# A change to a kernel

A Trainium2 kernel in raw Bass. Each change is traced through the code before it is run; then its result is given, and at the end why.

## The inputs

From the reference program:

~~~python
kernel_name = 'mk_decoder_preln_d1_seqx_r8_1f55f2'
~~~

The reference program's inputs, by name, type and shape:

~~~text
x: float32 [4, 256, 256]
ctx_512: float32 [4, 1601, 64]
L0_attn_wq: float32 [2048, 256]
L0_attn_wk: float32 [512, 256]
L0_attn_wv: float32 [512, 256]
L0_attn_wo: float32 [256, 2048]
L0_xattn_Wq: float32 [256, 256]
L0_xattn_Wkv_expand: float32 [512, 64]
L0_xattn_Wout: float32 [256, 256]
L0_ffn_w_gate: float32 [256, 1024]
L0_ffn_w_up: float32 [256, 1024]
L0_ffn_w_down: float32 [1024, 256]
~~~

## The kernel

This version passes the check below. Parts that the changes do not touch are left out, as marked.

~~~python
from contextlib import ExitStack
import numpy as np
import concourse.bass as bass
from concourse import mybir
ALU = mybir.AluOpType
# ... lines 6 to 11 stand in the diff
KT = D // P
TT = S // P
H, KV, HD = 32, 8, 64
R = H // KV
HALF = HD // 2
WIN = 32
QB = 32
NQB = S // QB
WK = QB + WIN
PAIRS = KV // 2
GROUPS = KV // 4
QG = GROUPS * R
RG = QG + GROUPS
XH, XD, L = 16, 16, 64
HG = XH * XD // P
# ... lines 27 to 32 stand in the diff
EPS = 1e-5
# ... lines 34 to 47 stand in the diff
        n = NEXT_USES.index(name)
        return n % NM, n // NM
    last = isinstance(b, int) and b == B - 1
    n = (LAST_USES if last else USES).index(name)
    before = len([m for m in range(len(NEXT_USES)) if m % NM == n % NM])
    per = len([m for m in range(len(USES)) if m % NM == n % NM])
# ... lines 54 to 57 left out
def build(nc, x, ctxT, wqk, wv, wo, xwq, xwk, xwv, xwo, wgu, wd, trig, masks, ident, rowmask, out):
    es = ExitStack()
    with es:
        def sb(name, shape, dt=F32):
            return es.enter_context(nc.sbuf_tensor(name, shape, dt))
        def sem(name):
            return es.enter_context(nc.semaphore(name))
        wqk_sb = sb("wqk_sb", [P, KT, RG, 2, P])
        wv_sb = sb("wv_sb", [P, KT, KV * HD])
        wo_sb = sb("wo_sb", [P, PAIRS, R, D])
        xwq_sb = sb("xwq_sb", [P, KT, D])
# ... lines 69 to 75 stand in the diff
        mask_f = sb("mask_f", [P, 2 * WK + P])
        ident_sb = sb("ident_sb", [P, P])
# ... lines 78 to 95 stand in the diff
        total = sb("total", [P, ND, 8])
        inv = sb("inv", [P, ND, 8])
        pT = sb("pT", [P, 2, 512])
        ctx_sb = sb("ctx_sb", [L, S])
        k2T = sb("k2T", [P, HG, S])
# ... lines 101 to 110 stand in the diff
        s_ident = sem("s_ident")
        s_trig = sem("s_trig")
        s_masks = sem("s_masks")
# ... lines 114 to 121 stand in the diff
        s_zero = sem("s_zero")
        s_cbf = sem("s_cbf")
# ... lines 124 to 127 left out
        s_var = sem("s_var")
        s_rstd = sem("s_rstd")
# ... lines 130 to 135 stand in the diff
        s_exp = sem("s_exp")
        s_sum = sem("s_sum")
        s_inv = sem("s_inv")
        s_norm = sem("s_norm")
# ... lines 140 to 146 left out
        s_mag = sem("s_mag")
        s_beats = sem("s_beats")
# ... lines 149 to 152 left out
        def bank(name, b):
            k, _ = ring_use(name, b)
            return ps[:, BANK_M + k, :]
        def half_banks(name, b):
            return bank(name, b).rearrange("p (t n) -> p t n", t=2)
        def wait_filled(eng, name, b):
            k, n = ring_use(name, b)
            eng.wait_ge(s_filled[k], n + 1)
# ... lines 161 to 172 stand in the diff
            def load_x(b):
                return x[b].rearrange("(t p) d -> p t d", p=P)
            sp.dma_start(x_ln[:], load_x(0)).then_inc(s_xln, 16)
            sp.dma_start(ident_sb[:], ident).then_inc(s_ident, 16)
            for g in (QG, QG + 1):
                sp.dma_start(wqk_sb[:, :, g], wqk[:, :, g]).then_inc(s_wk, 16)
            sp.dma_start(trig_sb[:], trig).then_inc(s_trig, 16)
            sp.dma_start(wv_sb[:], wv).then_inc(s_wv, 16)
            for g in range(0, QG, 2):
                sp.dma_start(wqk_sb[:, :, g:g + 2], wqk[:, :, g:g + 2]).then_inc(s_wq, 16)
            sp.dma_start(mask_f[:], masks).then_inc(s_masks, 16)
            sp.dma_start(rowmask_sb[:], rowmask).then_inc(s_masks, 16)
            sp.dma_start(xwk_sb[:], xwk).then_inc(s_xw, 16)
            sp.dma_start(xwv_sb[:], xwv).then_inc(s_xw, 16)
            sp.dma_start(ctx_sb[:], ctxT[0]).then_inc(s_ctx, 16)
            sp.dma_start(x_res[:], load_x(0)).then_inc(s_xres, 16)
# ... lines 189 to 202 stand in the diff
                    sp.wait_ge(s_out, 16 * (b + 1))
                    sp.dma_start(x_res[:], load_x(b + 1)).then_inc(s_xres, 16)
            sp.wait_ge(s_out, 16 * B)
        @block.tensor
        def _(pe):
            def claim(name, b):
# ... lines 209 to 221 stand in the diff
                claim(name, b)
                o = half_banks(name, b)
                for half in range(2):
                    for k in range(KT):
                        mm = pe.matmul(o[:, half, :], wqk_sb[:, k, g, half, :], xnT[:, 0, k, :],
                                       start=(k == 0), stop=(k == KT - 1))
                mm.then_inc(filled(name, b), 1)
            def v_tile(name, b, t):
                claim(name, b)
                for k in range(KT):
                    mm = pe.matmul(bank(name, b), xnT[:, 0, k, t * P:(t + 1) * P], wv_sb[:, k, :],
                                   start=(k == 0), stop=(k == KT - 1))
                mm.then_inc(filled(name, b), 1)
            def unit_scores(b, i):
# ... lines 236 to 255 left out
                else:
                    j = i - NQB
                    if j == 0:
                        wait_drained(pe, "xq", b)
# ... lines 260 to 268 left out
                    mm = pe.matmul(o, q2T[:, h0 // HPT, tile * P:(tile + 1) * P],
                                   k2d[:, h0 // HPT, h0 % HPT:h0 % HPT + n, 0:(tile + 1) * P],
                                   start=False, stop=True, skip_group_check=True)
                mm.then_inc(s_score, 1)
            def unit_transpose(b, i):
                u = UNITS * b + i
                pe.wait_ge(s_norm, u + 1)
                if not (isinstance(b, int) and u < 2):
                    pe.wait_ge(s_pT, u - 1)
                for c in range(4):
                    mm = pe.transpose(ps[:, BANK_PT + i % 2, c * P:(c + 1) * P],
                                      prob[:, i % ND, c * P:(c + 1) * P], ident_sb[:])
                mm.then_inc(s_tr, 1)
            def unit_values(b, i):
                u = UNITS * b + i
                pe.wait_ge(s_pT, u + 1)
# ... lines 285 to 292 stand in the diff
                        pe.wait_ge(s_oT, NQB * b + i)
                    for p in range(PAIRS):
                        mm = pe.matmul(ps[:, BANK_O, p * P:(p + 1) * P], vb[:, i, p, :], pT_i[:, p, :],
                                       start=True, stop=True)
# ... lines 297 to 303 stand in the diff
                    for pair in range(2 - tile):
                        quad = (h0 + 2 * pair) % HPT // 2
                        o = ps[32 * quad:32 * quad + 32, BANK_O, :].rearrange("p (g s) -> p g s", g=HG)
                        n = 0
                        for h in range(2):
                            for kt in range(tile + 1):
                                c = (2 * pair + h) if tile == 0 else 2 * h + kt
                                mm = pe.matmul(o[:, h0 // HPT, tile * P:(tile + 1) * P],
# ... lines 312 to 314 left out
                mm.then_inc(s_av, 1)
            def window_out(b, t):
                if t == 0:
                    claim("wo", b)
                pe.wait_ge(s_oT, NQB * b + NQB // TT * (t + 1))
                n = 0
                for p in range(PAIRS):
                    for r in range(R):
                        mm = pe.matmul(half_banks("wo", b)[:, t, :], qs[:, p, t * P:(t + 1) * P, r],
                                       wo_sb[:, p, r, :], start=(n == 0), stop=(n == H // 2 - 1))
# ... lines 325 to 332 stand in the diff
                                   start=True, stop=True)
                mm.then_inc(filled("xk", b), 1)
                claim("xv", b)
                for t in range(TT):
                    mm = pe.matmul(half_banks("xv", b)[:, t, :], ctx_sb[:, t * P:(t + 1) * P], xwv_sb[:],
                                   start=True, stop=True)
                mm.then_inc(filled("xv", b), 1)
            def cross_q(b):
                claim("xq", b)
                wait_drained(pe, "ln2", b)
                for g in range(HG):
                    for k in range(KT):
                        mm = pe.matmul(half_banks("xq", b)[:, g, :], xwq_sb[:, k, g * P:(g + 1) * P],
                                       xnT[:, 1, k, :], start=(k == 0), stop=(k == KT - 1))
                mm.then_inc(filled("xq", b), 1)
            def cross_out(b):
                claim("out", b)
                pe.wait_ge(s_o2T, b + 1)
                for t in range(TT):
                    for g in range(HG):
                        mm = pe.matmul(half_banks("out", b)[:, t, :], o2T[:, g, t * P:(t + 1) * P],
                                       xwo_sb[:, g, :], start=(g == 0), stop=(g == HG - 1))
                mm.then_inc(filled("out", b), 1)
            def gate_up(b, c, j):
                for w, name in enumerate(("gate", "up")):
# ... lines 358 to 366 stand in the diff
                    claim("down", b)
                for j in range(4):
                    pe.wait_ge(s_kept, 4 * (FC * b + c) + j + 1)
                    for t in range(TT):
                        mm = pe.matmul(half_banks("down", b)[:, t, :], hidden[:, c, j, t * P:(t + 1) * P],
                                       wd_sb[:, c * 4 + j, :], start=(c == 0 and t == 0 and j == 0),
                                       stop=(c == FC - 1 and j == 3), skip_group_check=True)
                if c == FC - 1:
                    mm.then_inc(filled("down", b), 1)
            def batch(b, more):
# ... lines 377 to 386 stand in the diff
                        wait_drained(pe, "ln1", b)
                        rope_group("k0", b, QG)
                    if i == 9:
# ... lines 390 to 407 stand in the diff
                    if LAG_T <= i < XU + LAG_T:
                        unit_transpose(b, NQB + i - LAG_T)
                    if i in X_FILL and more:
# ... lines 411 to 431 stand in the diff
            rope_group("k1", None, QG + 1)
            pe.wait_ge(s_wv, 16)
            v_tile("v0", None, 0)
            v_tile("v1", None, 1)
            pe.wait_ge(s_wq, 16 * (QG // 2))
            for g in range(QG):
                rope_group(f"q{g}", None, g)
            pe.wait_ge(s_cbf, 2)
# ... lines 440 to 452 stand in the diff
                dve.wait_ge(s_stats, n)
                for t in range(TT):
                    ins = dve.bn_aggr(moments[:, which, t, :], stats[:, which, t, :])
                ins.then_inc(s_mom, 1)
                dve.wait_ge(s_mom, n)
# ... lines 458 to 465 stand in the diff
                wait_filled(dve, name, b)
                if n > 2:
                    dve.wait_ge(s_addP, pool_sums(n - 2))
# ... lines 469 to 477 stand in the diff
                cos, sin = rope[:, ring, 0], rope[:, ring, 1]
                if g < QG:
                    G, r = g // R, g % R
                    for up in range(2):
                        rows = slice(64 * up, 64 * up + 64)
                        ins = dve.tensor_tensor(qs[64:128, 2 * G + up, :, r], cos[rows, 1, :], sin[rows, 0, :],
                                                ALU.add)
                else:
                    G = g - QG
                    for i in range(4):
                        rows = slice(32 * i, 32 * i + 32)
                        to = 64 + 32 * (i % 2)
                        ins = dve.tensor_tensor(kd[to:to + 32, 2 * G + i // 2, i % 2, WIN:], cos[rows, 1, :],
                                                sin[rows, 0, :], ALU.add)
                ins.then_inc(s_addV, 1)
            def unit_shape(i):
                return dict(g=8 if i < NQB else (4 if i - NQB < XU0 else 2))
            def unit_max(b, i):
                u = UNITS * b + i
                g = unit_shape(i)["g"]
                src = ps[:, BANK_S + i % 2, :].rearrange("p (g k) -> p g k", g=g)
                dve.wait_ge(s_score, u + 1)
                if i >= NQB:
                    dve.tensor_reduce(mx[:, i % ND, 0:g], src, AX.X, ALU.max, negate=True).then_inc(s_max, 1)
                    return
                dve.tensor_reduce(mx[:, i % ND, 0:g], src, AX.X, ALU.max).then_inc(s_max, 1)
# ... lines 504 to 506 left out
                dve.tensor_tensor(prob[:, i % ND, :].rearrange("p (g k) -> p g k", g=g), src,
                                  mx[:, i % ND, 0:g].unsqueeze(2).broadcast_to([P, g, 512 // g]),
                                  ALU.subtract).then_inc(s_sub, 1)
            def unit_sum(b, i):
# ... lines 511 to 516 left out
                                      AX.X, ALU.add).then_inc(s_sum, 1)
                    dve.wait_ge(s_sum, NQB * b + i + 1)
# ... lines 519 to 526 stand in the diff
            def chunk_values(b, c, j):
                wait_filled(dve, f"up{c}{j}", b)
                wait_drained(dve, f"gate{c}{j}", b)
                h = hidden[:, c, 2 * j:2 * j + 2, :]
                dve.tensor_tensor(h, h, half_banks(f"up{c}{j}", b), ALU.mult)\
                   .then_inc(drained(f"up{c}{j}", b), 1)
            def sparsify(b, c):
                n = FC * b + c + 1
                dve.wait_ge(s_mag, n)
                dve.tensor_tensor(beats[:, 0:2, :], mag[:, 0::2, :], mag[:, 1::2, :], ALU.is_ge)
                dve.tensor_tensor(beats[:, 2:4, :], mag[:, 0:2, :], mag[:, 2:4, :], ALU.is_ge)
                dve.tensor_tensor(beats[:, 4, :], mag[:, 0, :], mag[:, 3, :], ALU.is_ge)
                dve.tensor_tensor(beats[:, 5, :], mag[:, 1, :], mag[:, 2, :], ALU.is_ge).then_inc(s_beats, 1)
                dve.wait_ge(s_beats, n)
                b01, b23, b02, b13, b03, b12 = (beats[:, k, :] for k in range(6))
                dve.tensor_tensor(part[:, 0:2, :], beats[:, 2:4, :], beats[:, 4:6, :], ALU.add)
                dve.tensor_tensor(part[:, 2, :], b02, b12, ALU.add)
                dve.tensor_tensor(part[:, 3, :], b13, b03, ALU.add).then_inc(s_part, 1)
                dve.wait_ge(s_part, n)
                dve.tensor_tensor(wins[:, 0, :], part[:, 0, :], b01, ALU.add)
                dve.tensor_tensor(wins[:, 1, :], part[:, 1, :], b01, ALU.subtract)
                dve.tensor_tensor(wins[:, 2, :], b23, part[:, 2, :], ALU.subtract)
                dve.tensor_tensor(wins[:, 3, :], part[:, 3, :], b23, ALU.add).then_inc(s_wins, 1)
                dve.wait_ge(s_wins, n)
                for j, (op, least) in enumerate(((ALU.is_ge, 2.0), (ALU.is_ge, 1.0), (ALU.is_ge, 0.0),
                                                 (ALU.is_le, 1.0))):
                    dve.scalar_tensor_tensor(hidden[:, c, j, :], wins[:, j, :], least, hidden[:, c, j, :],
                                             op, ALU.mult).then_inc(s_kept, 1)
            def add_out(b):
                wait_filled(dve, "down", b)
                dve.tensor_tensor(x_res[:], half_banks("down", b), x_res[:], ALU.add)\
                   .then_inc(drained("down", b), 1)
            def next_group(name, b, g, k):
                n = RG * (b + 1) + k
# ... lines 561 to 574 stand in the diff
                        next_group("k0", b, QG, 1)
                    if i == 10 and more:
                        next_group("k1", b, QG + 1, 2)
                wait_filled(dve, "wo", b)
                dve.wait_ge(s_xres, 16 * (b + 1))
# ... lines 580 to 586 stand in the diff
                for i in range(XU + LAG_V):
                    if i < XU:
                        unit_max(b, NQB + i)
                    if 1 <= i <= XU:
# ... lines 591 to 610 stand in the diff
            layer_norm(x_ln, 0, 1)
# ... lines 612 to 616 left out
            for g in range(GROUPS):
                rope_group(f"k{g}", None, QG + g, g + 1)
                rope_sums(f"k{g}", None, QG + g, g + 1)
# ... lines 620 to 625 stand in the diff
                batch(b, b + 1 < B)
        @block.gpsimd
        def _(pool):
            def inverse_root(which, n):
                pool.wait_ge(s_var, n)
                pool.tensor_tensor(rstd[:, which, :], vareps[:, which, :], power[:], ALU.pow).then_inc(s_rstd, 1)
            def rope_sums(name, b, g, n):
                wait_drained(pool, name, b)
                ring = (n - 1) % 2
                cos, sin = rope[:, ring, 0], rope[:, ring, 1]
                done = pool_sums(n - 1)
                if g < QG:
                    G, r = g // R, g % R
                    for up in range(2):
                        if done + up:
                            pool.wait_ge(s_addP, done + up)
                        rows = slice(64 * up, 64 * up + 64)
                        pool.tensor_tensor(qs[0:64, 2 * G + up, :, r], cos[rows, 0, :], sin[rows, 1, :],
                                           ALU.subtract).then_inc(s_addP, 1)
                else:
                    G = g - QG
                    for i in range(4):
                        if done + i:
                            pool.wait_ge(s_addP, done + i)
                        rows = slice(32 * i, 32 * i + 32)
                        to = 32 * (i % 2)
                        pool.tensor_tensor(kd[to:to + 32, 2 * G + i // 2, i % 2, WIN:], cos[rows, 0, :],
                                           sin[rows, 1, :], ALU.subtract).then_inc(s_addP, 1)
            def unit_norm(b, i):
# ... lines 655 to 658 left out
                pool.tensor_tensor(p, p, inv[:, i % ND, 0:g].unsqueeze(2).broadcast_to([P, g, 512 // g]),
                                   ALU.mult).then_inc(s_norm, 1)
            def next_group(name, b, g, k):
                rope_sums(name, b, g, RG * (b + 1) + k)
            def after_sums(b, k):
                pool.wait_ge(s_addP, pool_sums(RG) * (b + 1) + pool_sums(k))
# ... lines 665 to 671 stand in the diff
                    pool.wait_ge(s_norm, UNITS * b + NQB)
                    next_group("k0", b, QG, 1)
                    next_group("k1", b, QG + 1, 2)
                    after_sums(b, 2)
                inverse_root(1, 3 * b + (3 if more else 2))
                if more:
# ... lines 678 to 681 left out
                for i in range(XU + LAG_V):
                    if 1 <= i <= XU:
                        unit_norm(b, NQB + i - 1)
                    if i in X_FILL and more:
                        pool.wait_ge(s_norm, UNITS * b + NQB + min(i, XU))
                        g = X_FILL[i]
                        next_group(f"q{g}", b, g, 3 + g)
                        after_sums(b, 3 + g)
                inverse_root(2, 3 * b + (4 if more else 3))
                if more:
                    pool.wait_ge(s_rstd, 3 * b + 4)
                    for g in range(5, QG):
                        next_group(f"q{g}", b, g, 3 + g)
# ... lines 695 to 697 left out
            pool.memset(vb[:], 0.0).then_inc(s_zero, 1)
# ... lines 699 to 706 left out
        def _(act):
            def copy_norm(name, b, which):
# ... lines 709 to 727 stand in the diff
                    act.wait_ge(s_sub, NQB * b + i + 1)
                    act.activation(prob[:, i % ND, :], prob[:, i % ND, :], ACT.Exp, scale=HD ** -0.5)\
                       .then_inc(s_exp, 1)
                    return
                act.wait_ge(s_max, u + 1)
                act.wait_ge(s_tr, u - ND + 1)
                g = 4 if i - NQB < XU0 else 2
                k = 512 // g
                for h in range(g):
                    ins = act.activation(prob[:, i % ND, h * k:(h + 1) * k],
                                         ps[:, BANK_S + i % 2, h * k:(h + 1) * k], ACT.Exp,
                                         bias=mx[:, i % ND, h:h + 1], accum_out=total[:, i % ND, h:h + 1])
                ins.then_inc(s_exp, 1)
            def unit_pT(b, i):
                u = UNITS * b + i
                act.wait_ge(s_tr, u + 1)
                if not (isinstance(b, int) and u < 2):
                    act.wait_ge(s_av, u - 1)
                act.activation(pT[:, i % 2, :], ps[:, BANK_PT + i % 2, :], ACT.Copy).then_inc(s_pT, 1)
            def unit_out(b, i):
                act.wait_ge(s_av, UNITS * b + i + 1)
                act.activation(qs_rows[:, :, i * P:(i + 1) * P],
# ... lines 750 to 757 stand in the diff
                    for t in range(TT):
                        ins = act.activation(v2z[:, t, e::2, e * XD:(e + 1) * XD], src[:, t, :, e, :], ACT.Copy)
# ... lines 760 to 815 stand in the diff
def constants():
    inv_freq = (1.0 / np.float32(10000.0) ** (np.arange(0, HD, 2, dtype=np.float32) / np.float32(HD)))
    angle = np.arange(S, dtype=np.float32)[:, None] * inv_freq.astype(np.float32)[None, :]
    cos, sin = np.cos(angle).T, np.sin(angle).T
    trig = np.tile(np.stack([cos, sin], axis=1), (4, 1, 1)).astype(np.float32)
    q, k = np.arange(QB)[:, None], np.arange(WK)[None, :]
    hidden = (k > WIN + q) | (k < q)
    first = hidden | (k < WIN)
# ... lines 824 to 827 left out
    return trig, masks, np.eye(P, dtype=np.float32), rowmask
# ... lines 829 to 861 left out
~~~

## The check

Each version is built for the chip and then run in the instruction-level simulator with its race detector on. The run must end, and the outputs must be finite and agree with the reference within bounds. A version can fail by a data race, a semaphore race, a deadlock, NaN or inf, wrong values, a read of memory that it has not written, or a refusal by the build. The simulator fills memory that was never written with NaN and refuses most reads of bytes that still belong to an earlier tile.

## Change 1, to the kernel above

~~~diff
--- before.py
+++ after.py
@@ -6,6 +6,7 @@
 ACT = mybir.ActivationFunctionType
 AX = mybir.AxisListType
 F32 = mybir.dt.float32
+F32R = mybir.dt.float32r
 BF16 = mybir.dt.bfloat16
 P = 128
 B, S, D = 4, 256, 256
@@ -27,6 +28,8 @@
 HPT = P // XD
 XU0, XU1 = 4, 8
 XU = XU0 + XU1
+WCHUNKS = 4
+SPLIT_AT = {3: 0, 4: 1, 8: 2, 9: 3}
 UNITS = NQB + XU
 FF = 1024
 FC = FF // (4 * P)
@@ -34,14 +37,13 @@
 MASKED = -1.0e37
 LAG_T, LAG_V = 3, 4
 ND = 4
-X_FILL = {1: 2, 12: 3, 13: 4}
+X_FILL = {1: 2, 13: 3}
 BANK_S, BANK_PT, BANK_O, BANK_M = 0, 2, 4, 5
 NM = 3
-NEXT_USES = ["ln1", "k0", "k1", "v0", "v1"] + [f"q{g}" for g in range(QG)]
-USES = (["xk", "xv", "ln1", "k0", "wo", "k1", "v0", "v1", "q0", "ln2", "xq", "q1", "q2", "q3", "q4",
-         "out", "q5", "q6", "ln3"]
-        + [f"{w}{c}{j}" for c in range(FC) for j in range(2) for w in ("gate", "up")]
-        + ["q7", "down"])
+NEXT_USES = ["ln1", "k0", "k1", "v0", "v1"] + [f"q{g}" for g in range(QG)] + ["xk", "xv"]
+USES = (["ln1", "k0", "wo", "k1", "v0", "v1", "q0", "q1", "ln2", "xq", "q2", "q3", "q4",
+         "out", "q5", "q6", "ln3", "gate00", "up00", "gate01", "up01", "q7", "gate10", "up10",
+         "gate11", "up11", "down", "xk", "xv"])
 LAST_USES = [u for u in USES if u not in NEXT_USES]
 def ring_use(name, b):
     if b is None:
@@ -69,7 +71,8 @@
         xwk_sb = sb("xwk_sb", [L, D])
         xwv_sb = sb("xwv_sb", [L, D])
         xwo_sb = sb("xwo_sb", [P, HG, D])
-        wgu_sb = sb("wgu_sb", [P, KT, 2, FC * 4, P])
+        wgu_hi = sb("wgu_hi", [P, KT, 2, FC * 4, P], F32R)
+        wgu_lo = sb("wgu_lo", [P, KT, 2, FC * 4, P], F32R)
         wd_sb = sb("wd_sb", [P, FC * 4, D])
         trig_sb = sb("trig_sb", [P, 2, S])
         mask_sb = sb("mask_sb", [P, 2 * WK + P], BF16)
@@ -78,18 +81,23 @@
         ident_bf = sb("ident_bf", [P, P], BF16)
         rowmask_sb = sb("rowmask_sb", [P, HPT])
         power = sb("power", [P, TT])
+        wcols = KT * 2 * FC * 4 * P // WCHUNKS
+        raw = sb("raw", [P, 2, wcols])
         x_ln = sb("x_ln", [P, TT, D])
         x_res = sb("x_res", [P, TT, D])
         stats = sb("stats", [P, 3, TT, 6])
         moments = sb("moments", [P, 3, TT, 2])
         vareps = sb("vareps", [P, 3, TT])
         rstd = sb("rstd", [P, 3, TT])
-        xn = sb("xn", [P, 3, TT, D])
-        xnT = sb("xnT", [P, 3, KT, S])
+        xn = sb("xn", [P, TT, D])
+        xnT = sb("xnT", [P, 2, KT, S])
+        x3_hi = sb("x3_hi", [P, KT, S], F32R)
+        x3_lo = sb("x3_lo", [P, KT, S], F32R)
         rope = sb("rope", [P, 2, 2, 2, S])
         qs = sb("qs", [P, PAIRS, S, R])
         qs_rows = qs[:].rearrange("p c s r -> p c (s r)")
         kd = sb("kd", [P, PAIRS, 2, WIN + S])
+        v_sb = sb("v_sb", [P, TT, KV * HD])
         vb = sb("vb", [P, NQB, PAIRS, 2 * HD])
         prob = sb("prob", [P, ND, 512])
         mx = sb("mx", [P, ND, 8])
@@ -101,10 +109,11 @@
         k2d = sb("k2d", [P, HG, HPT, S])
         v2z = sb("v2z", [P, TT, XH, 2 * XD])
         q2T = sb("q2T", [P, HG, S])
-        o2T = sb("o2T", [P, HG, S])
-        hidden = sb("hidden", [P, FC, 4, S])
-        mag = sb("mag", [P, 4, S])
-        beats = sb("beats", [P, 6, S], BF16)
+        o2T = q2T
+        work = k2d[:].rearrange("p g h s -> p (g h) s")
+        hidden = work[:, 0:4 * FC, :].rearrange("p (c j) s -> p c j s", c=FC)
+        mag = work[:, 4 * FC:4 * FC + 4, :]
+        beats = work[:, 4 * FC + 4:4 * FC + 7, :].bitcast(BF16).rearrange("p a (b s) -> p (a b) s", b=2)
         part = sb("part", [P, 4, S], BF16)
         wins = sb("wins", [P, 4, S], BF16)
         ps = es.enter_context(nc.psum_tensor("ps", [P, 8, 512], F32))
@@ -114,8 +123,8 @@
         s_wk = sem("s_wk")
         s_wq = sem("s_wq")
         s_wv = sem("s_wv")
-        s_wrest = [sem(f"s_w{n}") for n in ("wo", "xattn", "gu", "d")]
-        s_wo, s_xw, s_wgu, s_wd = s_wrest
+        s_wrest = [sem(f"s_w{n}") for n in ("wo", "xattn", "d")]
+        s_wo, s_xw, s_wd = s_wrest
         s_xln = sem("s_xln")
         s_xres = sem("s_xres")
         s_ctx = sem("s_ctx")
@@ -130,6 +139,11 @@
         s_xn = sem("s_xn")
         s_addP = sem("s_addP")
         s_addV = sem("s_addV")
+        s_vb = sem("s_vb")
+        s_x3hi = sem("s_x3hi")
+        s_wraw = [sem(f"s_wraw{k}") for k in range(2)]
+        s_whi = sem("s_whi")
+        s_wlo = sem("s_wlo")
         s_score = sem("s_score")
         s_max = sem("s_max")
         s_sub = sem("s_sub")
@@ -161,12 +175,16 @@
         def wait_drained(eng, name, b):
             k, n = ring_use(name, b)
             eng.wait_ge(s_drained[k], n + 1)
-        def wait_before(eng, name, b):
-            wait_drained(eng, name, b - 1 if not isinstance(b, int) or b else None)
+        def before(b):
+            return b - 1 if not isinstance(b, int) or b else None
         def filled(name, b):
             return s_filled[ring_use(name, b)[0]]
         def drained(name, b):
             return s_drained[ring_use(name, b)[0]]
+        flat = lambda w: w.rearrange("p k w c n -> p (k w c n)")
+        wgu_c = [flat(wgu)[:, c * wcols:(c + 1) * wcols] for c in range(WCHUNKS)]
+        hi_c = [flat(wgu_hi[:])[:, c * wcols:(c + 1) * wcols] for c in range(WCHUNKS)]
+        lo_c = [flat(wgu_lo[:])[:, c * wcols:(c + 1) * wcols] for c in range(WCHUNKS)]
         block = es.enter_context(nc.Block())
         @block.sync
         def _(sp):
@@ -189,14 +207,19 @@
             sp.dma_start(wo_sb[:], wo).then_inc(s_wo, 16)
             sp.dma_start(xwq_sb[:], xwq).then_inc(s_xw, 16)
             sp.dma_start(xwo_sb[:], xwo).then_inc(s_xw, 16)
-            sp.dma_start(wgu_sb[:], wgu).then_inc(s_wgu, 16)
+            for c in range(2):
+                sp.dma_start(raw[:, c, :], wgu_c[c]).then_inc(s_wraw[c], 16)
             sp.dma_start(wd_sb[:], wd).then_inc(s_wd, 16)
             for b in range(B):
                 if b + 1 < B:
                     sp.wait_ge(s_xn, 3 * b - 1 if b else 1)
                     sp.dma_start(x_ln[:], load_x(b + 1)).then_inc(s_xln, 16)
-                    wait_filled(sp, "xv", b)
+                    wait_filled(sp, "xv", before(b))
                     sp.dma_start(ctx_sb[:], ctxT[b + 1]).then_inc(s_ctx, 16)
+                if b == 0:
+                    for c in range(2, WCHUNKS):
+                        sp.wait_ge(s_wlo, c - 1)
+                        sp.dma_start(raw[:, c % 2, :], wgu_c[c]).then_inc(s_wraw[c % 2], 16)
                 wait_drained(sp, "down", b)
                 sp.dma_start(out[b].rearrange("(t p) d -> p t d", p=P), x_res[:]).then_inc(s_out, 16)
                 if b + 1 < B:
@@ -209,13 +232,13 @@
                 k, n = ring_use(name, b)
                 if not (isinstance(n, int) and n == 0):
                     pe.wait_ge(s_drained[k], n)
-            def transpose_norm(name, b, which, n):
+            def transpose_norm(name, b, n):
                 claim(name, b)
                 pe.wait_ge(s_xn, n)
                 o = half_banks(name, b)
                 for k in range(KT):
                     for t in range(TT):
-                        mm = pe.transpose(o[:, k, t * P:(t + 1) * P], xn[:, which, t, k * P:(k + 1) * P],
+                        mm = pe.transpose(o[:, k, t * P:(t + 1) * P], xn[:, t, k * P:(k + 1) * P],
                                           ident_sb[:])
                 mm.then_inc(filled(name, b), 1)
             def rope_group(name, b, g):
@@ -285,8 +308,7 @@
                 pT_i = pT[:, i % 2, :].rearrange("p (c n) -> p c n", c=4)
                 if i < NQB:
                     if i == 0:
-                        wait_before(pe, "v0", b)
-                        wait_before(pe, "v1", b)
+                        pe.wait_ge(s_vb, b + 1)
                         if not (isinstance(b, int) and b == 0):
                             pe.wait_ge(s_o2T, b)
                     else:
@@ -297,7 +319,7 @@
                 else:
                     j = i - NQB
                     if j == 0:
-                        wait_drained(pe, "xv", b)
+                        wait_drained(pe, "xv", before(b))
                         pe.wait_ge(s_oT, NQB * (b + 1))
                     tile = 0 if j < XU0 else 1
                     h0 = j * 4 if tile == 0 else (j - XU0) * 2
@@ -325,8 +347,8 @@
                         n += 1
                 if t == TT - 1:
                     mm.then_inc(filled("wo", b), 1)
-            def latent_kv(b):
-                pe.wait_ge(s_ctx, 16 * (b + 1))
+            def latent_kv(b, n):
+                pe.wait_ge(s_ctx, 16 * n)
                 claim("xk", b)
                 for g in range(HG):
                     mm = pe.matmul(half_banks("xk", b)[:, g, :], xwk_sb[:, g * P:(g + 1) * P], ctx_sb[:],
@@ -358,9 +380,12 @@
                     use = f"{name}{c}{j}"
                     claim(use, b)
                     for m in range(2):
-                        for k in range(KT):
-                            mm = pe.matmul(half_banks(use, b)[:, m, :], wgu_sb[:, k, w, c * 4 + 2 * j + m, :],
-                                           xnT[:, 2, k, :], start=(k == 0), stop=(k == KT - 1))
+                        at = c * 4 + 2 * j + m
+                        parts = [(wp[:, k, w, at, :], xp[:, k, :]) for k in range(KT)
+                                 for wp, xp in ((wgu_hi, x3_hi), (wgu_lo, x3_hi), (wgu_hi, x3_lo))]
+                        for n, (wp, xp) in enumerate(parts):
+                            mm = pe.matmul(half_banks(use, b)[:, m, :], wp, xp, start=(n == 0),
+                                           stop=(n == len(parts) - 1))
                     mm.then_inc(filled(use, b), 1)
             def down(b, c):
                 if c == 0:
@@ -377,10 +402,8 @@
                 for i in range(NQB + LAG_V):
                     if i < NQB:
                         unit_scores(b, i)
-                    if i == 1:
-                        latent_kv(b)
-                    if i == 4 and more:
-                        transpose_norm("ln1", b, 0, 3 * b + 2)
+                    if i == 2 and more:
+                        transpose_norm("ln1", b, 3 * b + 2)
                     if LAG_T <= i < NQB + LAG_T:
                         unit_transpose(b, i - LAG_T)
                     if i == 8 and more:
@@ -390,18 +413,17 @@
                         window_out(b, 0)
                     if i == 10 and more:
                         rope_group("k1", b, QG + 1)
-                    if i == 11 and more:
-                        v_tile("v0", b, 0)
                     if i >= LAG_V:
                         unit_values(b, i - LAG_V)
+                if more:
+                    v_tile("v0", b, 0)
                 window_out(b, 1)
                 if more:
                     v_tile("v1", b, 1)
                     rope_group("q0", b, 0)
-                transpose_norm("ln2", b, 1, 3 * b + (3 if more else 2))
+                    rope_group("q1", b, 1)
+                transpose_norm("ln2", b, 3 * b + (3 if more else 2))
                 cross_q(b)
-                if more:
-                    rope_group("q1", b, 1)
                 for i in range(XU + LAG_V):
                     if i < XU:
                         unit_scores(b, NQB + i)
@@ -411,21 +433,28 @@
                         rope_group(f"q{X_FILL[i]}", b, X_FILL[i])
                     if i >= LAG_V:
                         unit_values(b, NQB + i - LAG_V)
+                if more:
+                    rope_group("q4", b, 4)
                 cross_out(b)
                 if more:
                     rope_group("q5", b, 5)
                     rope_group("q6", b, 6)
-                transpose_norm("ln3", b, 2, 3 * b + (4 if more else 3))
+                transpose_norm("ln3", b, 3 * b + (4 if more else 3))
+                if isinstance(b, int) and b == 0:
+                    pe.wait_ge(s_wlo, WCHUNKS)
                 wait_drained(pe, "ln3", b)
-                for c in range(FC):
-                    for j in range(2):
-                        gate_up(b, c, j)
+                for j in range(2):
+                    gate_up(b, 0, j)
                 if more:
                     rope_group("q7", b, 7)
-                for c in range(FC):
-                    down(b, c)
+                for j in range(2):
+                    gate_up(b, 1, j)
+                down(b, 0)
+                if more:
+                    latent_kv(b, b + 2)
+                down(b, 1)
             pe.wait_ge(s_ident, 16)
-            transpose_norm("ln1", None, 0, 1)
+            transpose_norm("ln1", None, 1)
             wait_drained(pe, "ln1", None)
             pe.wait_ge(s_wk, 16 * GROUPS)
             rope_group("k0", None, QG)
@@ -440,13 +469,13 @@
             pe.wait_ge(s_zero, 3)
             pe.wait_ge(s_wo, 16)
             pe.wait_ge(s_xw, 16 * 4)
-            pe.wait_ge(s_wgu, 16)
+            latent_kv(None, 1)
             pe.wait_ge(s_wd, 16)
             for b in range(B):
                 batch(b, b + 1 < B)
         @block.vector
         def _(dve):
-            def layer_norm(src, which, n):
+            def layer_norm(src, which, n, prior=None):
                 for t in range(TT):
                     ins = dve.bn_stats(stats[:, which, t, :], src[:, t, :])
                 ins.then_inc(s_stats, 1)
@@ -458,8 +487,10 @@
                 dve.tensor_scalar(vareps[:, which, :], moments[:, which, :, 1], EPS, None,
                                   ALU.add).then_inc(s_var, 1)
                 dve.wait_ge(s_rstd, n)
+                if prior:
+                    wait_filled(dve, *prior)
                 for t in range(TT):
-                    ins = dve.tensor_scalar(xn[:, which, t, :], src[:, t, :], moments[:, which, t, 0:1],
+                    ins = dve.tensor_scalar(xn[:, t, :], src[:, t, :], moments[:, which, t, 0:1],
                                             rstd[:, which, t:t + 1], ALU.subtract, ALU.mult)
                 ins.then_inc(s_xn, 1)
             def rope_group(name, b, g, n):
@@ -469,9 +500,9 @@
                 src = half_banks(name, b)
                 ring = (n - 1) % 2
                 cos, sin = rope[:, ring, 0], rope[:, ring, 1]
-                dve.tensor_tensor(cos, src, trig_sb[:, 0:1, :].broadcast_to([P, 2, S]), ALU.mult)
-                dve.tensor_tensor(sin, src, trig_sb[:, 1:2, :].broadcast_to([P, 2, S]), ALU.mult)\
-                   .then_inc(drained(name, b), 1)
+                for by, to in enumerate((cos, sin)):
+                    ins = dve.tensor_tensor(to, src, trig_sb[:, by:by + 1, :].broadcast_to([P, 2, S]), ALU.mult)
+                ins.then_inc(drained(name, b), 1)
             def rope_sums(name, b, g, n):
                 wait_drained(dve, name, b)
                 ring = (n - 1) % 2
@@ -519,8 +550,20 @@
                 if not (isinstance(b, int) and u < ND):
                     dve.wait_ge(s_norm, u - ND + 1)
                 dve.reciprocal(inv[:, i % ND, 0:g], total[:, i % ND, 0:g]).then_inc(s_inv, 1)
+            def v_blocks(b, q):
+                if q % (P // QB) == 0:
+                    wait_drained(dve, f"v{q // (P // QB)}", b)
+                rows = slice(q % (P // QB) * QB, q % (P // QB) * QB + QB)
+                src = v_sb[rows, q // (P // QB), :].rearrange("p (c e d) -> p c e d", c=PAIRS, e=2)
+                for e in range(2):
+                    for own in range(2 if q + 1 < NQB else 1):
+                        u = q + own
+                        to = 64 * e + WIN * (1 - own)
+                        ins = dve.tensor_copy(vb[to:to + QB, u, :, e * HD:(e + 1) * HD], src[:, :, e, :])
+                if q == NQB - 1:
+                    ins.then_inc(s_vb, 1)
             def cross_keys(b):
-                wait_drained(dve, "xk", b)
+                wait_drained(dve, "xk", before(b))
                 for h in range(HPT):
                     ins = dve.tensor_scalar(k2d[:, 1, h, :], k2T[:, 1, :], rowmask_sb[:, h:h + 1], None, ALU.mult)
                 ins.then_inc(s_k2v, 1)
@@ -561,14 +604,15 @@
                 rope_group(name, b, g, n)
                 rope_sums(name, b, g, n)
             def batch(b, more):
+                first = isinstance(b, int) and b == 0
                 for i in range(NQB + LAG_V):
                     if i < NQB:
                         unit_max(b, i)
                     if 1 <= i <= NQB:
                         unit_sum(b, i - 1)
-                    if i == 1 and more:
+                    if i == 0 and more:
                         dve.wait_ge(s_xln, 16 * (b + 2))
-                        layer_norm(x_ln, 0, 3 * b + 2)
+                        layer_norm(x_ln, 0, 3 * b + 2, ("ln1", None) if first else ("ln3", b - 1))
                     if i == 5:
                         cross_keys(b)
                     if i == 9 and more:
@@ -580,7 +624,7 @@
                 dve.tensor_tensor(x_res[:], half_banks("wo", b), x_res[:], ALU.add)\
                    .then_inc(drained("wo", b), 1)
                 wait_drained(dve, "wo", b)
-                layer_norm(x_res, 1, 3 * b + (3 if more else 2))
+                layer_norm(x_res, 1, 3 * b + (3 if more else 2), ("ln1", b) if more else ("ln3", b - 1))
                 if more:
                     next_group("q0", b, 0, 3)
                     next_group("q1", b, 1, 4)
@@ -591,20 +635,34 @@
                         unit_sum(b, NQB + i - 1)
                     if i in X_FILL and more:
                         next_group(f"q{X_FILL[i]}", b, X_FILL[i], 3 + X_FILL[i])
+                    if 3 <= i < 3 + NQB and more:
+                        v_blocks(b, i - 3)
+                    if i in SPLIT_AT and first:
+                        c = SPLIT_AT[i]
+                        dve.wait_ge(s_whi, c + 1)
+                        dve.tensor_tensor(lo_c[c], raw[:, c % 2, :], hi_c[c].bitcast(F32), ALU.subtract)\
+                           .then_inc(s_wlo, 1)
+                if more:
+                    next_group("q4", b, 4, 7)
                 wait_filled(dve, "out", b)
                 dve.tensor_tensor(x_res[:], half_banks("out", b), x_res[:], ALU.add)\
                    .then_inc(drained("out", b), 1)
                 wait_drained(dve, "out", b)
-                layer_norm(x_res, 2, 3 * b + (4 if more else 3))
+                layer_norm(x_res, 2, 3 * b + (4 if more else 3), ("ln2", b))
+                dve.wait_ge(s_x3hi, b + 1)
+                dve.tensor_tensor(x3_lo[:], half_banks("ln3", b), x3_hi[:].bitcast(F32), ALU.subtract)\
+                   .then_inc(drained("ln3", b), 1)
                 if more:
                     next_group("q5", b, 5, 8)
                     next_group("q6", b, 6, 9)
-                for c in range(FC):
-                    for j in range(2):
-                        chunk_values(b, c, j)
-                    sparsify(b, c)
+                for j in range(2):
+                    chunk_values(b, 0, j)
                 if more:
                     next_group("q7", b, 7, 10)
+                sparsify(b, 0)
+                for j in range(2):
+                    chunk_values(b, 1, j)
+                sparsify(b, 1)
                 add_out(b)
             dve.memset(power[:], -0.5).then_inc(s_zero, 1)
             dve.wait_ge(s_xln, 16)
@@ -620,6 +678,7 @@
             for g in range(QG):
                 rope_group(f"q{g}", None, g, GROUPS + g + 1)
                 rope_sums(f"q{g}", None, g, GROUPS + g + 1)
+                v_blocks(None, g)
             dve.wait_ge(s_masks, 32)
             dve.tensor_copy(mask_sb[:], mask_f[:]).then_inc(s_cbf, 1)
             for b in range(B):
@@ -665,7 +724,7 @@
             def batch(b, more):
                 after_sums(b, 0)
                 for i in range(NQB):
-                    if i == 1 and more:
+                    if i == 0 and more:
                         inverse_root(0, 3 * b + 2)
                     unit_norm(b, i)
                 if more:
@@ -709,19 +768,9 @@
                 wait_filled(act, name, b)
                 act.activation(xnT[:, which], half_banks(name, b), ACT.Copy)\
                    .then_inc(drained(name, b), 1)
-            def v_blocks(name, b, t):
+            def v_copy(name, b, t):
                 wait_filled(act, name, b)
-                src = bank(name, b).rearrange("p (c e d) -> p c e d", c=PAIRS, e=2)
-                for q in range(P // QB):
-                    u = P // QB * t + q
-                    for e in range(2):
-                        for own in range(2):
-                            if u + 1 - own >= NQB:
-                                continue
-                            to = 64 * e + WIN * own
-                            ins = act.activation(vb[to:to + QB, u + 1 - own, :, e * HD:(e + 1) * HD],
-                                                 src[q * QB:(q + 1) * QB, :, e, :], ACT.Copy)
-                ins.then_inc(drained(name, b), 1)
+                act.activation(v_sb[:, t, :], bank(name, b), ACT.Copy).then_inc(drained(name, b), 1)
             def unit_exp(b, i):
                 u = UNITS * b + i
                 if i < NQB:
@@ -750,8 +799,7 @@
                                ps[:, BANK_O, :].rearrange("p (c n) -> p c n", c=PAIRS), ACT.Copy).then_inc(s_oT, 1)
             def latent_kv(b):
                 wait_filled(act, "xk", b)
-                act.activation(k2T[:], half_banks("xk", b), ACT.Copy)\
-                   .then_inc(drained("xk", b), 1)
+                act.activation(k2T[:], half_banks("xk", b), ACT.Copy).then_inc(drained("xk", b), 1)
                 wait_filled(act, "xv", b)
                 src = half_banks("xv", b).rearrange("p t (h e d) -> p t h e d", h=XH // 2, e=2)
                 for e in range(2):
@@ -760,56 +808,67 @@
                 ins.then_inc(drained("xv", b), 1)
             def cross_keys(b, h):
                 if h == 0:
-                    wait_drained(act, "xk", b)
+                    wait_drained(act, "xk", before(b))
                 ins = act.activation(k2d[:, 0, h, :], k2T[:, 0, :], ACT.Copy, scale=rowmask_sb[:, h:h + 1])
                 if h == HPT - 1:
                     ins.then_inc(s_k2a, 1)
+            def gate(b, c, j):
+                use = f"gate{c}{j}"
+                wait_filled(act, use, b)
+                act.activation(hidden[:, c, 2 * j:2 * j + 2, :], half_banks(use, b), ACT.Silu)\
+                   .then_inc(drained(use, b), 1)
+            def magnitudes(b, c):
+                wait_drained(act, f"up{c}1", b)
+                if c:
+                    act.wait_ge(s_beats, FC * b + c)
+                act.activation(mag, hidden[:, c], ACT.Abs).then_inc(s_mag, 1)
             def batch(b, more):
                 for i in range(NQB + LAG_V):
-                    if i < NQB:
-                        unit_exp(b, i)
-                    if i == 2:
-                        latent_kv(b)
-                    if i == 4 and more:
-                        copy_norm("ln1", b, 0)
                     if LAG_T <= i < NQB + LAG_T:
                         unit_pT(b, i - LAG_T)
                     if i >= LAG_V:
                         unit_out(b, i - LAG_V)
+                    if i < NQB:
+                        unit_exp(b, i)
+                    if i == 2 and more:
+                        copy_norm("ln1", b, 0)
                     if 3 <= i < 3 + HPT:
                         cross_keys(b, i - 3)
                 if more:
-                    v_blocks("v0", b, 0)
-                    v_blocks("v1", b, 1)
+                    v_copy("v0", b, 0)
+                    v_copy("v1", b, 1)
                 copy_norm("ln2", b, 1)
                 wait_filled(act, "xq", b)
                 act.activation(q2T[:], half_banks("xq", b), ACT.Copy, scale=XD ** -0.5)\
                    .then_inc(drained("xq", b), 1)
                 for i in range(XU + LAG_T):
+                    if i >= LAG_T:
+                        unit_pT(b, NQB + i - LAG_T)
                     if i < XU:
                         unit_exp(b, NQB + i)
-                    if i >= LAG_T:
-                        unit_pT(b, NQB + i - LAG_T)
+                    if i in SPLIT_AT and isinstance(b, int) and b == 0:
+                        c = SPLIT_AT[i]
+                        act.wait_ge(s_wraw[c % 2], 16 * (c // 2 + 1))
+                        act.activation(hi_c[c], raw[:, c % 2, :], ACT.Copy).then_inc(s_whi, 1)
                 act.wait_ge(s_av, UNITS * (b + 1))
                 act.activation(o2T[:], ps[:, BANK_O, :].rearrange("p (g s) -> p g s", g=HG), ACT.Copy)\
                    .then_inc(s_o2T, 1)
-                copy_norm("ln3", b, 2)
-                for c in range(FC):
-                    for j in range(2):
-                        use = f"gate{c}{j}"
-                        wait_filled(act, use, b)
-                        if not (isinstance(b, int) and b == 0):
-                            wait_filled(act, "down", b - 1)
-                        act.activation(hidden[:, c, 2 * j:2 * j + 2, :], half_banks(use, b), ACT.Silu)\
-                   .then_inc(drained(use, b), 1)
-                    wait_drained(act, f"up{c}1", b)
-                    if c or not (isinstance(b, int) and b == 0):
-                        act.wait_ge(s_beats, FC * b + c)
-                    act.activation(mag[:], hidden[:, c], ACT.Abs).then_inc(s_mag, 1)
+                wait_filled(act, "ln3", b)
+                act.activation(x3_hi[:], half_banks("ln3", b), ACT.Copy).then_inc(s_x3hi, 1)
+                for j in range(2):
+                    gate(b, 0, j)
+                magnitudes(b, 0)
+                for j in range(2):
+                    gate(b, 1, j)
+                magnitudes(b, 1)
+                if more:
+                    latent_kv(b)
+                    wait_filled(act, "down", b)
             copy_norm("ln1", None, 0)
+            v_copy("v0", None, 0)
+            v_copy("v1", None, 1)
             act.wait_ge(s_zero, 3)
-            v_blocks("v0", None, 0)
-            v_blocks("v1", None, 1)
+            latent_kv(None)
             act.wait_ge(s_masks, 32)
             for b in range(B):
                 batch(b, b + 1 < B)
~~~

### Trace

1. The diff in order.
 - Constants: F32R, WCHUNKS=4, SPLIT_AT. X_FILL goes from {1:2, 12:3, 13:4} to {1:2, 13:3}. NEXT_USES and USES are reordered, with xk and xv last.
 - Buffers: wgu splits into wgu_hi and wgu_lo, with staging `raw`. There is one `xn`, a two-deep xnT, x3_hi and x3_lo, and v_sb. o2T aliases q2T; hidden, mag and beats alias k2d.
 - Semaphores: s_vb, s_x3hi, s_wraw, s_whi, s_wlo; s_wgu goes.
 - sync: raw chunk loads; ctx load gated on the previous xv.
 - PE: ln1 moves to i=2, v0, q1 and q4 move, latent_kv runs one batch ahead, gate_up takes three terms.
 - DVE: `prior` waits, v_blocks, weight split, x3_lo, q4 after the cross loop.
 - Pool: inverse_root(0) moves to i==0, nothing else.
 - ACT: v_copy, gate, magnitudes, x3_hi, latent_kv moved.

2. Space, bytes per partition.
 - Weights 88064 (wqk 20480, wv 4096, wo 16384, xwq 2048, xwk+xwv+xwo 4096, hi+lo 32768, wd 8192).
 - trig 2048, masks, idents, rowmask and power 2344, raw 8192, x_ln+x_res 4096, small statistics 240.
 - xn 2048, xnT 4096, x3 4096, rope 8192, qs 16384, kd 9216, v_sb 4096, vb 16384.
 - prob 8192, mx/total/inv 384, pT 4096, ctx 1024, k2T 2048, k2d 16384, v2z 4096, q2T 2048, part+wins 4096.
 - The total is 211864. The Trainium skill's SBUF page leaves about 208 KiB, so about 1,000 bytes remain.

3. Ring order. Does PE issue in the order of USES? Per batch it issues ln1(0), k0(1), wo(2), k1(3), v0(4), v1(5), q0(6), q1(7), ln2(8), xq(9), q2(10), q3(11), q4(12), out(13), q5, q6, ln3(16), gate00..up01, q7(21), gate10..up11, down(26), xk(27), xv(28). `wo` stays open in bank 2 over k1 (0) and v0 (1), and v1 (2) comes after it is filled. `down` is open in bank 2 while xk and xv take 0 and 1. The prologue order ln1, k0, k1, v0, v1, q0..q7, xk, xv equals NEXT_USES.

4. One xn. Could a norm overwrite xn before PE has transposed the last one? ln1 waits for ("ln1", None) or ("ln3", b-1) filled, ln2 for ("ln1", b), ln3 for ("ln2", b). At i=0 pool runs inverse_root(0, 3b+2) before unit_norm(b, 0), so s_rstd can arrive. Closed.

5. k2d aliasing. Rows 0-7 are hidden, 8-11 mag, 12-14 beats. ACT writes hidden after `act.wait_ge(s_av, UNITS * (b + 1))`, so the score matmuls are done. ACT's next cross_keys comes after `wait_filled(act, "down", b)`. DVE's next write of rows 8-15 follows its own s_beats and s_wins waits. o2T over q2T is guarded by the same s_av wait.

6. vb. The move from ACT to DVE takes the writes out from behind ACT's `wait_ge(s_zero, 3)`. Is the pool memset ordered before DVE's prologue v_blocks? DVE waits for s_rstd from pool in its first layer_norm; pool's lines after `memset(vb...)` are left out, so its order cannot be read. In the batch, v_blocks starts at cross i=3, after DVE waited for wo filled, hence after the window value matmuls. PE waits s_vb >= b+1: the prologue gives 1, batch 0 gives 2. The blocks (u=q at 64e+32, u=q+1 at 64e) match the removed ACT code.

7. Weight split in batch 0. Chunk 2 enters raw[:,0] after s_wlo>=1 and chunk 3 enters raw[:,1] after s_wlo>=2. ACT waits s_wraw 16, 16, 32, 32. DVE waits s_whi c+1 after unit_max(i), so ACT's unit_exp(i) is not blocked. PE waits s_wlo>=4. No cycle.

8. X_FILL on each engine. It lost q4. PE has an added `rope_group("q4", b, 4)` after the cross loop, and DVE has an added `next_group("q4", b, 4, 7)`. Where does pool run q4? Its cross loop does `if i in X_FILL and more: ... next_group(f"q{g}", b, g, 3 + g)`, now only for q2 (i=1) and q3 (i=13). Its tail is `for g in range(5, QG)`: q5, q6, q7. The pool hunk touches only the inverse_root index. Lines 678-681 and 695-697 are left out, but they are unchanged, and the passing version already did q4 through X_FILL[13]. A q4 there as well would have done it twice. So pool never sums q4.

9. Consequence, with numbers. s_addP rises only in pool's rope_sums: 4 per k group, 2 per q group, so pool_sums(RG)=8+16=24.
 - After the prologue it is 24.
 - Batch 0: k0, k1 give 32; q0, q1 give 36; q2 gives 38; q3 gives 40. `after_sums(b, 3 + 3)` wants 24+8+8=40, met.
 - Tail, q5: n = 10+8 = 18, `done = pool_sums(n - 1)` = 24+8+10 = 42. With up=0, `pool.wait_ge(s_addP, done + up)` waits for 42.
 - The value is 40, and only pool itself could raise it. Pool stops for ever.

10. Spread. DVE's q5 waits for pool_sums(16)=40 and passes. Its q6 (n=19) waits for pool_sums(17)=42 and stops. PE's ln3 is then filled, but chunk_values never runs, `up` banks are not drained, and `down` never completes; sync waits for it. Is any part of this schedule-dependent? No: the count is short by 2 on every order. Batch 0 has more=True, so it is met at once.

11. Weighing. The hang in batch 0 is certain from printed lines. The vb memset order in step 6 is only a possibility resting on unseen lines. A lane of qs for q4 would also hold old data, but that batch is never reached. The forecast is a deadlock at pool's wait before the q5 sums.

Verdict before the run: it deadlocks (chance of passing: 3 in 100).

### Result

The version deadlocked.

~~~text
DeadlockException: Deadlock detected!
simulate(): machine quiescent with 50 timeline(s) still parked — deadlock:
  core 0 I-2836: parked on SemWait { wait: SyncWait { sync_type: semaphore, id: 125, ant_name: Some("s_addP"), wait_mode: sem_ge_imm, wait_value: Some(42), wait_reg: None }, receive_overhead_ns: 7 }
  core 0 I-3993: parked on SemWait { wait: SyncWait { sync_type: semaphore, id: 125, ant_name: Some("s_addP"), wait_mode: sem_ge_imm, wait_value: Some(42), wait_reg: None }, receive_overhead_ns: 35 }
  core 0 I-4466: parked on SemWait { wait: SyncWait { sync_type: semaphore, id: 115, ant_name: Some("s_filled1"), wait_mode: sem_ge_imm, wait_value: Some(12), wait_reg: None }, receive_overhead_ns: 8 }
[cut]
~~~

## Trying a fix

Steps 8 and 9 found it: the two `s_addP` waits for 42 match pool's q5 and DVE's q6, and `s_filled1` 12 is gate01, downstream; the rest is cut. Pool must sum q4 between q3 and q5, so its tail starts at 4.

~~~diff
--- before.py
+++ after.py
@@ -750,5 +750,5 @@
                 if more:
                     pool.wait_ge(s_rstd, 3 * b + 4)
-                    for g in range(5, QG):
+                    for g in range(4, QG):
                         next_group(f"q{g}", b, g, 3 + g)
             pool.wait_ge(s_zero, 1)
~~~

Pool now sums q4 after the third norm's root, raising `s_addP` from 40 to 42 before q5 and to 48 at batch end. DVE drains q4 before that norm and its q5 needs only 40, so no cycle arises. No space is added. The remaining risk is a fault hidden behind batch 0's stop: the aliases on `k2d`, the ring waits or the split products. Those orders hold in the printed code, so a pass is likely. Chance of passing: 86 in 100.

The patched version passed the check.

The run confirms that starting Pool's tail at 4 cures the deadlock; the patched version was not run on a chip. Nothing of the change is given up, though Pool's q4 sums now also wait for the third norm's `s_rstd`. A `next_group` for q4 with `after_sums(b, 7)` behind it, before `inverse_root(2, ...)`, would by the printed waits be another place. "`s_filled1` 12 is gate01" is likely, not shown: the message names no use, and part of `ring_use` is left out.

## Why change 1 failed

The rule comes from the code's own counts: each rope group must be summed on Pool in its turn, because only Pool's `rope_sums` raises `s_addP`, and the next sums wait for the total of all groups before them. Before the change, entry 13 of `X_FILL` ran q4 on PE, DVE and Pool alike. A chip would hang too, since no engine can raise the semaphore (not run).

The trace in hindsight. Steps 8 and 9 decided it: the Pool calls were listed per group and 40 against 42 was counted; the message shows the wait for 42 twice, though not the value 40.

One phrase is too wide. Step 8: "So pool never sums q4". Pool skips q4 only in the batches; the 24 of step 9 already includes q4's two prologue increments. Step 4 also leaves out the last batch, where ln2 waits for ("ln3", b - 1) and not for ("ln1", b); its conclusion stands.

Step 6 left the order of the `vb` memset open because Pool's lines are left out. The patched version changes nothing there, so the simulator found no race in it; that settles nothing for a chip. Step 9's values of `pool_sums` were inferred, its definition being left out; the 42 in the message agrees. The space total of 211864 recounts correctly.

To carry over. When a work item leaves a schedule table that several engines read and is re-added by hand, check that every engine that used the table has the new call, and recount the running semaphore total at the next wait.
